# A change to a kernel

A Trainium2 kernel in raw Bass. Each change is traced through the code before it is run; then its result is given, and at the end why.

## The inputs

From the reference program:

~~~python
kernel_name = 'mk_adaln_d2_jaxref_r8_11a483'
~~~

The reference program's inputs, by name, type and shape:

~~~text
L0_attn_inputs: float32 [8, 1024, 128]
L0_attn_Wq: float32 [128, 32]
L0_attn_Wk: float32 [128, 32]
L0_attn_Wvdown: float32 [128, 32]
L0_attn_Wvup: float32 [32, 128]
L0_ffn_Wg: float32 [128, 128]
L0_ffn_bg: float32 [128]
L0_ffn_We: float32 [8, 128, 128]
L0_ffn_be: float32 [8, 128]
L0_c: float32 [8, 128]
L0_wmod: float32 [128, 768]
L1_attn_Wq: float32 [128, 128]
L1_attn_Wk: float32 [128, 128]
L1_attn_Wv: float32 [128, 128]
L1_attn_Wout: float32 [128, 128]
L1_attn_bout: float32 [128]
L1_ffn_W1: float32 [8, 512, 128]
L1_ffn_b1: float32 [8, 512]
L1_ffn_W2: float32 [8, 128, 512]
L1_ffn_b2: float32 [8, 128]
L1_c: float32 [8, 128]
L1_wmod: float32 [128, 768]
~~~

## The kernel

This version passes the check below. Parts that the changes do not touch are left out, as marked.

~~~python
import numpy as np
import concourse.bass as bass
import concourse.mybir as mybir
F32 = mybir.dt.float32
BF16 = mybir.dt.bfloat16
U32 = mybir.dt.uint32
ALU = mybir.AluOpType
ACT = mybir.ActivationFunctionType
AX = mybir.AxisListType
P = 128
B, N, C = 8, 1024, 128
T = N // P
D0 = 32
EXPERTS = 8
HEADS, DH = 16, 8
INTER = 512
KC = INTER // P
BANK = 512
HALVES = N // BANK
EPS = 1e-5
NEG = float(np.finfo(np.float32).min)
PARTS = 3
Q_PART = (0, 0, 0, 1, 1, 2)
K_PART = (0, 1, 2, 0, 1, 0)
K_MAX = 96
K_EXP = K_MAX + PARTS
GROUP = 4
GROUPS = HEADS // GROUP
SLOTS = 3
VW = DH + 1
LEAD = 3
class Semaphores:
    def __init__(self, nc, ctx):
        self.nc, self.ctx, self.made, self.value = nc, ctx, {}, {}
    def mark(self, name, by):
        if name not in self.made:
            self.made[name] = self.ctx.enter_context(self.nc.semaphore(name))
            self.value[name] = 0
        self.value[name] += by
        return name, self.value[name]
class Queue:
    def __init__(self, engine, sems):
        self.engine, self.sems, self.reached = engine, sems, {}
    def wait(self, *marks):
        for m in marks:
            if m is not None and self.reached.get(m[0], 0) < m[1]:
                self.reached[m[0]] = m[1]
                self.engine.wait_ge(self.sems.made[m[0]], m[1])
    def raises(self, instruction, signal, by):
        if signal is None:
            return None
        m = self.sems.mark(signal, by)
        instruction.then_inc(self.sems.made[signal], by)
        return m
    def do(self, issue, signal=None):
        return self.raises(issue(self.engine), signal, 1)
    def dma(self, out, in_, signal):
        return self.raises(self.engine.dma_start(out, in_), signal, 16)
class Bank:
    def __init__(self, view):
        self.view, self.free = view, None
class Ring:
    def __init__(self, banks):
        self.banks, self.at = banks, 0
    def take(self):
        self.at += 1
        return self.banks[(self.at - 1) % len(self.banks)]
def build(nc, ctx, x_in, Wq0, Wk0, Wvdown, Wvup, Wg, bg, We, be, c0, wmod0,
          Wq1, Wk1, Wv1, Wout, bout, W1, b1, W2, b2, c1, wmod1, consts, select, out):
    sems = Semaphores(nc, ctx)
    pe, act, dve, pool, sp = (Queue(e, sems) for e in (nc.tensor, nc.scalar, nc.vector, nc.gpsimd, nc.sync))
    def sb(name, shape, dt=F32):
        return ctx.enter_context(nc.sbuf_tensor(name, shape, dt))
    psum = [ctx.enter_context(nc.psum_tensor(f"psum{i}", [P, BANK], F32)) for i in range(8)]
    pv_psum = psum[0]
    pv_bank = Bank(pv_psum[:, :])
    ring = Ring([Bank(t[:, :]) for t in psum[1:]])
    def take():
        bank = ring.take()
        pe.wait(bank.free)
        return bank
    const_sb = sb("consts", [P, 2 * P + EXPERTS])
    ident, tril, iota8 = const_sb[:, 0:P], const_sb[:, P:2 * P], const_sb[:, 2 * P:]
    ident_bf = sb("ident_bf", [P, P], BF16)
# ... lines 85 to 88 left out
    wg, we = sb("wg", [C, C]), sb("we", [C, EXPERTS, C])
# ... lines 90 to 98 left out
    xn_f, hT_f = sb("xn_f", [P, T, C]), sb("hT_f", [C, N])
    st_f, mv_f, sm_f = sb("st_f", [P, T, 6]), sb("mv_f", [P, T, 2]), sb("sm_f", [P, 3, T])
    wv0b = sb("wv0b", [C, C])
    qk1_parts = [sb("q1_parts", [P, PARTS, N], BF16), sb("k1_parts", [P, PARTS, N], BF16)]
    qk0_parts = qk1_parts[0][0:2 * D0, :, :]
    rest = sb("rest", [P, N])
    q0_ops, k0_ops = qk1_parts[1][0:3 * D0, 0:2, :], sb("k0_ops", [3 * D0, 2, N], BF16)
    v0 = sb("v0", [P, T, C + 1])
    v0_later = sb("v0_later", [P, T - 1, C + 1])
# ... lines 108 to 110 left out
    mx0 = sb("mx0", [P, T])
    top8, idx8 = sb("top8", [P, T, 8]), sb("idx8", [P, T, 8], U32)
    eidx, eidx_f = sb("eidx", [P, T], U32), sb("eidx_f", [P, T])
    ngmx, gsum, gp = sb("ngmx", [P, T]), sb("gsum", [P, T]), sb("gp", [P, T])
    onehot = sb("onehot", [P, T, PARTS, EXPERTS], BF16)
    onehotT = sb("onehotT", [PARTS * EXPERTS, N], BF16)
    hm = sb("hm", [C, EXPERTS, P])
    q_ops = sb("q_ops", [P, SLOTS, GROUP, N], BF16)
    k_ops = sb("k_ops", [P, SLOTS, GROUP, N], BF16)
    v1 = [sb(f"v1_{i}", [P, T, HEADS, VW]) for i in range(2)]
    p_sb = [sb(f"p{i}", [P, N]) for i in range(4)]
    mx = [sb(f"row_max{i}", [P, GROUP * T, HALVES]) for i in range(2)]
    nm = sb("nm", [P, GROUP * T])
    nm_f, nm_r = sb("nm_f", [GROUP * T, P]), sb("nm_r", [GROUP * T, P])
    nm_parts = [sb(f"nm_parts{i}", [GROUP * T, PARTS, P], BF16) for i in range(2)]
    o_sb = sb("o_sb", [P, BANK])
    numer = [sb(f"numer{i}", [HEADS * DH, N]) for i in range(2)]
    sums = sb("sums", [HEADS * T, P])
    over_sums = sb("over_sums", [HEADS * DH, N])
    xn_b = sb("xn_b", [P, T, C])
    hT_b = sb("hT_b", [C, N])
    st_b, mv_b, sm_b = sb("st_b", [P, T, 6]), sb("mv_b", [P, T, 2]), sb("sm_b", [P, 3, T])
# ... lines 133 to 143 left out
    sums_dram = nc.dram_tensor("over_sums_rows", [HEADS, N], F32, kind="Internal").ap()
    parts_dram = nc.dram_tensor("parts", [2, 2, PARTS, P, N], BF16, kind="Internal").ap()
    def load(dst, src, signal="in_setup"):
        return sp.dma(dst, src, signal)
    x_loaded = {}
    def load_x(b, after=None):
        sp.wait(after)
        x_loaded[b] = sp.dma(xs[b % 4][:, :, :], x_in[b].rearrange("(t p) c -> p t c", p=P), f"in_x{b % 4}")
    load_x(0)
    for dst, src in ((const_sb[:, :], consts), (c_sb[:, 0, :], c0), (c_sb[:, 1, :], c1),
                     (wmod[0][:, :, :], wmod0.rearrange("k (j c) -> k j c", c=C)),
                     (wmod[1][:, :, :], wmod1.rearrange("k (j c) -> k j c", c=C)),
                     (wvd[:, :], Wvdown), (wvu[:, :], Wvup)):
        loaded = load(dst, src)
    loaded_first = loaded
    for dst, src in ((wqk0[:, 0:D0], Wq0), (wqk0[:, D0:], Wk0), (sel[:, :, :], select.rearrange("k (b p) -> k b p", p=P)),
                     (wg[:, :], Wg), (bg_rows[:, :], bg.partition_broadcast(P)),
                     (we[:, :, :], We.rearrange("e c f -> c e f")), (be_f[:, :], be),
                     (w_nat[:, 0, :], Wq1), (w_nat[:, 1, :], Wk1), (w_nat[:, 2, :], Wv1), (w_nat[:, 3, :], Wout),
                     (bout_rows[:, :], bout.partition_broadcast(P)),
                     (b1_nat[:, :], b1.rearrange("g (k o) -> (g k) o", o=P)), (b2_sb[:, :], b2)):
        loaded_rest = load(dst, src, "in_rest")
    load_x(1)
    k_zero = pool.do(lambda e: e.memset(k_ops[:, :, :, :].bitcast(F32), 0.0), "pool")
    mh_ready = dve.do(lambda e: e.memset(minus_half[:, :], -0.5), "dve")
    pv_bank.free = dve.do(lambda e: e.memset(pv_psum[:, :], 0.0), "dve")
    v0_ones = dve.do(lambda e: e.memset(v0[:, :, C:C + 1], 1.0), "dve")
    q_zero = dve.do(lambda e: e.memset(q_ops[:, :, :, :].bitcast(F32), 0.0), "dve")
    for v in v1:
        v1_ones = dve.do(lambda e, v=v: e.memset(v[:, :, :, DH:VW], 1.0), "dve")
    dve.wait(k_zero)
    k_ready = dve.do(lambda e: e.memset(k_ops[K_MAX:K_EXP, :, :, :], 1.0), "dve")
    act.wait(loaded_first)
    m = act.do(lambda e: e.activation(c_e[:, :, :], c_sb[:, :, :], ACT.Exp, scale=-1.0), "act")
    dve.wait(m)
    m = dve.do(lambda e: e.tensor_scalar(c_e[:, :, :], c_e[:, :, :], 1.0, None, ALU.add), "dve")
    dve.wait(m)
    m = dve.do(lambda e: e.reciprocal(c_e[:, :, :], c_e[:, :, :]), "dve")
    dve.wait(m)
    m = dve.do(lambda e: e.tensor_tensor(c_e[:, :, :], c_e[:, :, :], c_sb[:, :, :], op=ALU.mult), "dve")
    ident_ready = dve.do(lambda e: e.tensor_copy(ident_bf[:, :], ident), "dve")
    bank = take()
# ... lines 186 to 190 left out
    bank = take()
# ... lines 192 to 198 left out
    dve.do(lambda e, v=mod_view: e.tensor_copy(modT[:, :, 0::2, :], v[:, :, 0::2, :]), "dve")
    mod_ready = bank.free = dve.do(lambda e, v=mod_view: e.tensor_scalar(
        modT[:, :, 1::2, :], v[:, :, 1::2, :], 1.0, None, ALU.add), "dve")
    bank = take()
# ... lines 203 to 208 left out
    dve.do(lambda e, v=gate_view: e.tensor_scalar(gate_s, v, 0.0, 2.0, ALU.is_ge, ALU.mult), "dve")
# ... lines 210 to 217 left out
    bank = take()
# ... lines 219 to 221 left out
    bank = take()
# ... lines 223 to 226 left out
    act.wait(loaded_rest)
    wqk0_ready = act.do(lambda e: e.mul(wqk0[:, 0:D0], wqk0[:, 0:D0], D0 ** -0.5), "act")
    pe.wait(loaded_rest)
    bank = take()
    for j in range(4):
        m = pe.do(lambda e, j=j, v=bank.view: e.transpose(v[:, j * P:(j + 1) * P], w_nat[:, j, :], ident), "pe")
    act.wait(m)
    act.do(lambda e, v=bank.view: e.mul(wT1[:, 0:2, :], v[:, 0:2 * P].rearrange("p (j h) -> p j h", h=P), DH ** -0.25), "act")
    wT1_ready = bank.free = act.do(lambda e, v=bank.view: e.copy(
        wT1[:, 2:4, :], v[:, 2 * P:].rearrange("p (j h) -> p j h", h=P)), "act")
    bank = take()
    m = pe.do(lambda e, v=bank.view: e.transpose(v[:, 0:B * KC], b1_nat[:, :], ident[0:B * KC, 0:B * KC]), "pe")
    act.wait(m)
    b1T_ready = bank.free = act.do(lambda e, v=bank.view: e.copy(b1T[:, :], v[:, 0:B * KC]), "act")
    dve.wait(loaded_rest)
    m = dve.do(lambda e: e.tensor_copy(be_parts[:, 0, :], be_f[:, :]), "dve")
    dve.wait(m)
    m = dve.do(lambda e: e.tensor_tensor(be_r[:, :], be_f[:, :], be_parts[:, 0, :], op=ALU.subtract), "dve")
    dve.wait(m)
    m = dve.do(lambda e: e.tensor_copy(be_parts[:, 1, :], be_r[:, :]), "dve")
    dve.wait(m)
    m = dve.do(lambda e: e.tensor_tensor(be_parts[:, 2, :], be_r[:, :], be_parts[:, 1, :], op=ALU.subtract), "dve")
    sp.wait(m)
    for j in range(PARTS):
        be3_ready = sp.dma(be3[j * EXPERTS:(j + 1) * EXPERTS, :], be_parts[:, j, :], "be3")
    def normalize(src, ready, xn, xn_free, st, mv, sm):
        dve.wait(*ready)
        for t in range(T):
            m = dve.do(lambda e, t=t: e.bn_stats(st[:, t, :], src[:, t, :]), "dve")
            if t % 2:
                yield 0.25
        dve.wait(m)
        for t in range(T):
            m = dve.do(lambda e, t=t: e.bn_aggr(mv[:, t, :], st[:, t, :]), "dve")
        yield 0.25
        pool.wait(m, mh_ready)
        pool.do(lambda e: e.tensor_scalar(sm[:, 0, :], mv[:, :, 0], -1.0, 0.0, ALU.mult, ALU.add), "pool")
        m = pool.do(lambda e: e.tensor_scalar(sm[:, 1, :], mv[:, :, 1], 1.0, EPS, ALU.mult, ALU.add), "pool")
        pool.wait(m)
        m = pool.do(lambda e: e.tensor_tensor(sm[:, 2, :], sm[:, 1, :], minus_half[:, :], op=ALU.pow), "pool")
        pool.wait(m, xn_free)
        for t in range(T):
            m = pool.do(lambda e, t=t: e.tensor_scalar(
                xn[:, t, :], src[:, t, :], sm[:, 0, t:t + 1], sm[:, 2, t:t + 1], ALU.add, ALU.mult), "pool")
        for _ in range(4):
            yield 0.4
        return m
    def to_channels(xn, xn_ready, hT, hT_free, block, which, b):
        pe.wait(xn_ready, mod_ready)
        for half in range(HALVES):
            bank = take()
            for j in range(4):
                m = pe.do(lambda e, t=4 * half + j, o=bank.view[:, j * P:(j + 1) * P]: e.transpose(
                    o, xn[:, t, :], ident), "pe" if j == 3 else None)
            act.wait(m, hT_free, mod_ready)
            r = bank.free = act.do(lambda e, half=half, v=bank.view: e.activation(
                hT[:, half * BANK:(half + 1) * BANK], v, ACT.Identity,
                scale=modT[:, block, which + 1, b:b + 1], bias=modT[:, block, which, b:b + 1]), "act")
            yield 0.3
        return r, m
    state = {"hT_f": None, "xn_f": None, "rest": None, "wv0b": None, "ops0": None, "v0": None, "s0": [None, None],
             "p0T": [None, None], "onehotT": None, "hm": [None, None], "parts1": [None, None],
             "hT_b": wv0_ready, "xn_b": None, "over_sums": None, "w12": None, "qk0": None,
             "parts_read": [None, None]}
    gates_ready, qkv_ready, v1_ready, x2_ready = {}, {}, {}, {}
    gates_done, v1_done = {-3: None, -2: None, -1: None}, {-2: None, -1: None}
    numer_done, sums_done = {-2: gate_ready, -1: gate_ready}, {-1: None}
    def split_parts(parts, r, ready, rows):
        pool.wait(ready)
        m = pool.do(lambda e: e.tensor_tensor(r[0:rows, :], r[0:rows, :], parts[0:rows, 0, :], op=ALU.subtract), "pool")
        pool.wait(m)
        m = pool.do(lambda e: e.tensor_scalar(parts[0:rows, 1, :], r[0:rows, :], 1.0, 0.0, ALU.mult, ALU.add), "pool")
        pool.wait(m)
        return pool.do(lambda e: e.tensor_tensor(parts[0:rows, 2, :], r[0:rows, :], parts[0:rows, 1, :], op=ALU.subtract), "pool")
    def front(b):
        x, gate = xs[b % 4], gates[b % 3]
        bank = take()
        pe.wait(gate_ready, loaded_rest)
        m = pe.do(lambda e, v=bank.view: e.matmul(v, sel[:, b, :], gate_sb[:, :, :].rearrange("p j c -> p (j c)"),
                                                  start=True, stop=True), "pe")
        act.wait(m, gates_done[b - 3])
        gates_ready[b] = bank.free = act.do(lambda e, v=bank.view: e.copy(gate[:, :, :].rearrange("p j c -> p (j c)"), v), "act")
        pool.wait(gates_ready[b], wv0_ready, state["wv0b"])
        wv0b_ready = pool.do(lambda e: e.tensor_tensor(wv0b[:, :], wv0[:, :], gate[:, 0, :], op=ALU.mult), "pool")
        yield 0.5
        xn_ready = yield from normalize(x, [x_loaded[b]], xn_f, state["xn_f"], st_f, mv_f, sm_f)
        hT_ready, state["xn_f"] = yield from to_channels(xn_f, xn_ready, hT_f, state["hT_f"], 0, 0, b)
        for half in range(HALVES):
            cols = slice(half * BANK, (half + 1) * BANK)
            bank = take()
            pe.wait(hT_ready, wqk0_ready)
            m = pe.do(lambda e, cols=cols, v=bank.view: e.matmul(v[0:2 * D0, :], wqk0[:, :], hT_f[:, cols], start=True, stop=True), "pe")
            act.wait(m, state["qk0"], state["parts1"][0])
            act.do(lambda e, cols=cols, v=bank.view: e.copy(qk0_parts[:, 0, cols], v[0:2 * D0, :]), "act")
            act.wait(state["rest"])
            m = bank.free = act.do(lambda e, cols=cols, v=bank.view: e.copy(rest[0:2 * D0, cols], v[0:2 * D0, :]), "act")
            yield 0.5
        m = state["rest"] = split_parts(qk0_parts, rest, m, 2 * D0)
        sp.wait(m, state["ops0"], state["parts1"][1])
        lo, hi = qk0_parts[0:D0, :, :], qk0_parts[D0:2 * D0, :, :]
        for dst, src in ((q0_ops[0:D0, :, :], lo[:, 0:2, :]), (q0_ops[D0:2 * D0, 0, :], lo[:, 1, :]),
                         (q0_ops[D0:2 * D0, 1, :], lo[:, 0, :]), (q0_ops[2 * D0:, :, :], lo[:, 0:3:2, :]),
                         (k0_ops[0:D0, :, :], hi[:, 0:2, :]), (k0_ops[D0:2 * D0, :, :], hi[:, 0:2, :]),
                         (k0_ops[2 * D0:, 0, :], hi[:, 2, :]), (k0_ops[2 * D0:, 1, :], hi[:, 0, :])):
            ops0_ready = state["qk0"] = sp.dma(dst, src, "first_block_ops")
        yield 0.5
        for half in range(HALVES):
# ... lines 334 to 352 left out
        def scores(i):
            s, n = s0[i % 2], (i + 1) * P
            pool.wait(state["s0"][i % 2])
            if i < T - 1:
                marks = [pool.do(lambda e: e.memset(s[:, 0:P], NEG), "pool")]
            else:
                marks = []
            for c in range(0, n, BANK):
                w = min(BANK, n - c)
                bank = take()
                pe.wait(ops0_ready)
                for half in range(2):
                    m = pe.do(lambda e, half=half, c=c, w=w, v=bank.view: e.matmul(
                        v[:, 0:w], q0_ops[:, half, i * P:(i + 1) * P], k0_ops[:, half, c:c + w],
                        start=half == 0, stop=half == 1), "pe" if half else None)
                state["ops0"] = m
                act.wait(m, state["s0"][i % 2])
                m = bank.free = act.do(lambda e, c=c, w=w, v=bank.view: e.copy(s[:, P + c:P + c + w], v[:, 0:w]), "act")
                yield 0.3
            pool.wait(m)
            marks.append(pool.do(lambda e: e.tensor_tensor(s[:, n:n + P], s[:, n:n + P], tril, op=ALU.mult), "pool"))
            s_ready[i] = marks
        def softmax(i):
            s, n = s0[i % 2], (i + 1) * P
            dve.wait(*s_ready[i], state["rest"])
            m = dve.do(lambda e: e.tensor_scalar(rest[:, 0:n], s[:, P:P + n], 0.0, NEG, ALU.is_equal, ALU.mult), "dve")
            if n > BANK:
                yield 0.3
            dve.wait(m)
            m = dve.do(lambda e: e.tensor_tensor_reduce(
                out=s[:, P:P + n], in0=s[:, P:P + n], in1=rest[:, 0:n], scale=1.0, scalar=NEG,
                op0=ALU.add, op1=ALU.max, accum_out=mx0[:, i:i + 1]), "dve")
            state["rest"] = m
            if n > BANK:
                yield 0.3
            dve.wait(m)
            m = dve.do(lambda e: e.tensor_scalar(nm0[:, i:i + 1], mx0[:, i:i + 1], -1.0, None, ALU.mult), "dve")
            first = P if i == T - 1 else 0
            act.wait(m, *s_ready[i])
            p_ready[i] = act.do(lambda e: e.activation(s[:, first:P + n], s[:, first:P + n], ACT.Exp, bias=nm0[:, i:i + 1]), "act")
# ... lines 393 to 408 left out
        def times_v(i):
# ... lines 410 to 422 left out
            bank.free = dve.do(lambda e: e.scalar_tensor_tensor(
                x[:, i, :], o[:, 0:C], rs0[:, i:i + 1], x[:, i, :], ALU.mult, ALU.add), "dve")
            yield 0.22 * (i + 2)
            return bank.free
        for n in range(T + 3):
            if n >= 3:
                x1_ready = yield from times_v(n - 3)
            if 2 <= n < T + 2:
                yield from transpose_p(n - 2)
            if 1 <= n < T + 1:
                yield from softmax(n - 1)
            if n < T:
                yield from scores(n)
        xn_ready = yield from normalize(x, [x1_ready], xn_f, state["xn_f"], st_f, mv_f, sm_f)
        hT_ready, state["xn_f"] = yield from to_channels(xn_f, xn_ready, hT_f, state["hT_f"], 0, 2, b)
        logits = xn_f
        for half in range(HALVES):
            bank = take()
            pe.wait(hT_ready, loaded_rest)
            for j in range(4):
                t = 4 * half + j
                m = pe.do(lambda e, t=t, o=bank.view[:, j * C:(j + 1) * C]: e.matmul(
                    o, hT_f[:, t * P:(t + 1) * P], wg[:, :], start=True, stop=True), "pe" if j == 3 else None)
            dve.wait(m, state["xn_f"], loaded_rest)
            lg = bank.free = dve.do(lambda e, half=half, v=bank.view: e.tensor_tensor(
                logits[:, 4 * half:4 * half + 4, :], v.rearrange("p (t c) -> p t c", c=C),
# ... lines 449 to 482 left out
        bank = take()
        pe.wait(oh_ready, ident_ready)
        ohT = bank.view.bitcast(BF16)
        for t in range(T):
            m = pe.do(lambda e, t=t: e.transpose(ohT[0:PARTS * EXPERTS, t * P:(t + 1) * P],
                                                 onehot[:, t, :, :].rearrange("p r e -> p (r e)"), ident_bf[:, :]),
                      "pe" if t == T - 1 else None)
        act.wait(m, state["onehotT"])
        ohT_ready = bank.free = act.do(lambda e: e.copy(onehotT[:, :], ohT[0:PARTS * EXPERTS, :]), "act")
        yield 0.5
        picked = xn_f
        for t in range(T):
            for quad in range(EXPERTS // 4):
                bank = take()
                for j in range(4):
                    m = pe.do(lambda e, k=4 * quad + j, o=bank.view[:, j * P:(j + 1) * P]: e.matmul(
                        o, onehot[:, t, 0, k:k + 1].broadcast_to([P, P]), ident_bf[:, :], start=True, stop=True),
                        "pe" if j == 3 else None)
                dve.wait(m, state["hm"][quad])
                hm_ready = bank.free = dve.do(lambda e, quad=quad, t=t, v=bank.view: e.tensor_tensor(
                    hm[:, 4 * quad:4 * quad + 4, :], v.rearrange("p (k q) -> p k q", q=P),
                    hT_f[:, t * P:(t + 1) * P].unsqueeze(1).broadcast_to([C, 4, P]), op=ALU.mult), "dve")
                yield 0.35
            bank = take()
            o = bank.view[:, 0:C]
            pe.wait(ohT_ready, be3_ready)
            pe.do(lambda e, t=t: e.matmul(o, onehotT[:, t * P:(t + 1) * P], be3[:, :], start=True, stop=False))
            pe.wait(hm_ready)
            for k in range(EXPERTS):
                m = pe.do(lambda e, k=k: e.matmul(o, hm[:, k, :], we[:, k, :], start=False, stop=k == EXPERTS - 1),
                          "pe" if k % 4 == 3 else None)
                if k % 4 == 3:
                    state["hm"][k // 4] = m
            act.wait(m, gp_ready, exp_done)
            r = bank.free = act.do(lambda e, t=t: e.activation(picked[:, t, :], o, ACT.Relu, scale=gp[:, t:t + 1]), "act")
            yield 1.0
            if t % 4 == 3:
                tiles = slice(t - 3, t + 1)
                pool.wait(r)
                g = pool.do(lambda e, tiles=tiles: e.tensor_tensor(
                    picked[:, tiles, :], picked[:, tiles, :], gate[:, 1, :].unsqueeze(1).broadcast_to([P, 4, C]), op=ALU.mult), "pool")
                pool.wait(g)
                x2 = pool.do(lambda e, tiles=tiles: e.tensor_tensor(x[:, tiles, :], x[:, tiles, :], picked[:, tiles, :], op=ALU.add), "pool")
        state["hT_f"] = state["onehotT"] = m
        state["xn_f"] = x2
        yield 0.5
        xn_ready = yield from normalize(x, [x2], xn_f, state["xn_f"], st_f, mv_f, sm_f)
        x2_ready[b] = xn_ready
        hT_ready, state["xn_f"] = yield from to_channels(xn_f, xn_ready, hT_f, state["hT_f"], 1, 0, b)
        rests = (rest, xn_f[:, :, :].rearrange("p t c -> p (t c)"))
        for w, parts in enumerate(qk1_parts):
            r = rests[w]
            for half in range(HALVES):
# ... lines 536 to 538 left out
                m = pe.do(lambda e, w=w, cols=cols, v=bank.view: e.matmul(v, wT1[:, w, :], hT_f[:, cols], start=True, stop=True), "pe")
                act.wait(m, state["parts1"][w], state["ops0"] if w else state["qk0"])
                act.do(lambda e, cols=cols, v=bank.view, parts=parts: e.copy(parts[:, 0, cols], v), "act")
                act.wait(state["rest"] if w == 0 else state["xn_f"])
                m = bank.free = act.do(lambda e, cols=cols, v=bank.view, r=r: e.copy(r[:, cols], v), "act")
                yield 0.5
            m = split_parts(parts, r, m, P)
            if w == 0:
                state["rest"] = m
            else:
                state["xn_f"] = m
            sp.wait(m, state["parts_read"][b % 2])
            state["parts1"][w] = sp.dma(parts_dram[b % 2, w].rearrange("r p n -> p r n"), parts[:, :, :], f"parts{w}")
        qkv_ready[b] = list(state["parts1"])
        for half in range(HALVES):
            bank = take()
            for j in range(4):
                t = 4 * half + j
                m = pe.do(lambda e, t=t, o=bank.view[:, j * P:(j + 1) * P]: e.matmul(
                    o, hT_f[:, t * P:(t + 1) * P], wT1[:, 2, :], start=True, stop=True), "pe" if j == 3 else None)
            act.wait(m, v1_done[b - 2])
            v1_ready[b] = bank.free = act.do(lambda e, half=half, v=bank.view: e.copy(
                v1[b % 2][:, 4 * half:4 * half + 4, :, 0:DH], v.rearrange("p (t h d) -> p t h d", t=4, d=DH)), "act")
            yield 0.5
        state["hT_f"] = m
    slot_free, ops_ready, m_ready = [None] * SLOTS, {}, {}
    def load_operands(g):
        b, slot, h0 = g // GROUPS, g % SLOTS, (g % GROUPS) * GROUP
        sp.wait(*qkv_ready[b], slot_free[slot], q_zero, k_ready)
        for w, (ops, which) in enumerate(((q_ops, Q_PART), (k_ops, K_PART))):
            for r, part in enumerate(which):
                src = parts_dram[b % 2, w, part, h0 * DH:(h0 + GROUP) * DH, :].rearrange("(h d) n -> d h n", d=DH)
                ops_ready[g] = sp.dma(ops[r * DH:(r + 1) * DH, slot, :, :], src, f"operands{slot}")
        state["parts_read"][b % 2] = ops_ready[g]
    mx_free = [None, None]
    mx_ready = {}
    def maxima(pair):
        g = pair // 2
        slot = g % SLOTS
        for hh in range(2):
            h = 2 * (pair % 2) + hh
# ... lines 580 to 592 left out
    def subtract_maxima(g):
        parts, slot = nm_parts[g % 2], g % SLOTS
        dve.wait(mx_ready[g], nm_free[0])
        mx_free[g % 2] = m = dve.do(lambda e: e.tensor_reduce(nm[:, :], mx[g % 2][:, :, :], axis=AX.X, op=ALU.max, negate=True), "dve")
        yield 0.5
        bank = take()
        pe.wait(m)
        nm_free[0] = m = pe.do(lambda e: e.transpose(bank.view[0:GROUP * T, 0:P], nm[:, :], ident), "pe")
        act.wait(m, nm_parts_free[g % 2], nm_free[1])
        hi = act.do(lambda e: e.copy(parts[:, 0, :], bank.view[0:GROUP * T, 0:P]), "act")
        bank.free = m = act.do(lambda e: e.copy(nm_f[:, :], bank.view[0:GROUP * T, 0:P]), "act")
        yield 0.5
        pool.wait(m, hi)
        m = pool.do(lambda e: e.tensor_tensor(nm_r[:, :], nm_f[:, :], parts[:, 0, :], op=ALU.subtract), "pool")
        pool.wait(m)
        m = pool.do(lambda e: e.tensor_scalar(parts[:, 1, :], nm_r[:, :], 1.0, 0.0, ALU.mult, ALU.add), "pool")
        pool.wait(m)
        nm_free[1] = m = pool.do(lambda e: e.tensor_tensor(parts[:, 2, :], nm_r[:, :], parts[:, 1, :], op=ALU.subtract), "pool")
        sp.wait(m)
        for j in range(PARTS):
            dst = q_ops[K_MAX + j:K_MAX + j + 1, slot, :, :].rearrange("o h (i q) -> o (h i) q", q=P)
            m_ready[g] = nm_parts_free[g % 2] = sp.dma(dst, parts[:, j, :], f"maxima{g % 2}")
        yield 0.5
# ... lines 616 to 618 left out
    exps = {}
    def score_step(step, hh):
        pair, kb = divmod(step, T)
        g = pair // 2
        slot, h = g % SLOTS, 2 * (pair % 2) + hh
# ... lines 624 to 632 left out
        if kb == T - 1 and pair % 2 and hh:
            slot_free[slot] = m
    def value_step(step):
        pair, kb = divmod(step, T)
        b, hp = divmod(pair, HEADS // 2)
        v = v1[b % 2]
        if kb == 0:
            pe.wait(pv_bank.free, v1_ready[b], v1_ones)
        pe.wait(exps[step, 0], exps[step, 1])
        for hh in range(2):
            buf = (2 * step + hh) % 4
# ... lines 644 to 649 left out
        if kb < T - 1:
            return
        if hp == HEADS // 2 - 1:
            v1_done[b] = m
        act.wait(m, o_free[0])
        pv_bank.free = m = act.do(lambda e: e.copy(o_sb[:, :], pv_psum[:, :]), "act")
        sp.wait(m, numer_done[b - 2], sums_done[b - 1])
        for hh in range(2):
            for half in range(HALVES):
                q, r = 32 * (2 * hh + half), (2 * hp + hh) * DH
                sp.dma(numer[b % 2][r:r + DH, half * BANK:(half + 1) * BANK], o_sb[q:q + DH, :], "attention_out")
                row = (2 * hp + hh) * T + half * T // HALVES
                o_free[0] = out_ready[b] = sp.dma(sums[row:row + T // HALVES, :],
                                                  o_sb[q + DH:q + DH + 1, :].rearrange("o (i q) -> o i q", q=P), "attention_out")
    stored = {}
    def back_weights(b):
        gate = gates[b % 3]
        sp.wait(state["w12"], wT1_ready, gate_ready)
        sp.dma(w1_sb[:, :, :], W1[b].rearrange("(k o) c -> o k c", o=P), "in_w12")
        w12 = sp.dma(w2_sb[:, :], W2[b], "in_w12")
        pool.wait(gates_ready[b], wT1_ready, state["woutb"])
        pool.do(lambda e: e.tensor_tensor(woutb[:, :], wT1[:, 3, :], gate[:, 2, :], op=ALU.mult), "pool")
        wb = pool.do(lambda e: e.tensor_tensor(boutb[:, :], bout_rows[:, :], gate[:, 2, :], op=ALU.mult), "pool")
        yield 0.5
        bank = take()
        pe.wait(w12)
        for j in range(KC):
            m = pe.do(lambda e, j=j, o=bank.view[:, j * P:(j + 1) * P]: e.transpose(o, w2_sb[:, j * P:(j + 1) * P], ident),
                      "pe" if j == KC - 1 else None)
        act.wait(m, state["w12"])
        m = bank.free = act.do(lambda e, v=bank.view: e.copy(w2T[:, :, :].rearrange("p k c -> p (k c)"), v), "act")
        yield 0.5
        bank = take()
        pe.wait(m, b1T_ready)
        v = bank.view[:, 0:2 * C]
        for j in range(KC):
            pe.do(lambda e, j=j: e.matmul(v[:, 0:C], w1_sb[:, j, :], w2T[:, j, :], start=j == 0, stop=j == KC - 1))
        for j in range(KC):
            col = b1T[:, b * KC + j:b * KC + j + 1].broadcast_to([P, P])
            pe.do(lambda e, j=j, col=col: e.matmul(v[:, C:2 * C], col, w2T[:, j, :], start=j == 0, stop=False))
        state["w12"] = m = pe.do(lambda e: e.matmul(v[:, C:2 * C], sel[:, b, :], b2_sb[:, :], start=False, stop=True), "pe")
        dve.wait(m, gates_ready[b], state["wff"])
        wff_ready = bank.free = dve.do(lambda e: e.tensor_tensor(
            wff[:, :, :], v.rearrange("p (j c) -> p j c", c=C), gate[:, 3, :].unsqueeze(1).broadcast_to([P, 2, C]), op=ALU.mult), "dve")
        gates_done[b] = wff_ready
        yield 0.5
        return wb, wff_ready
    def rows(tile):
        return tile.unsqueeze(1).broadcast_to([P, T, C])
    def back(b):
        x = xs[b % 4]
        for _ in range(3):
            yield 0.5
        dve.wait(out_ready[b])
        m = dve.do(lambda e: e.reciprocal(sums[:, :], sums[:, :]), "dve")
        sp.wait(m)
        m = sums_done[b] = sp.dma(sums_dram.rearrange("h (i q) -> (h i) q", q=P), sums[:, :], "over_sums_out")
        yield 0.5
        sp.wait(m, state["over_sums"])
        spread = sp.dma(over_sums[:, :], sums_dram.unsqueeze(1).broadcast_to([HEADS, DH, N]), "over_sums_in")
        wb, wff_ready = yield from back_weights(b)
        a = numer[b % 2]
        for half in range(HALVES):
            cols = slice(half * BANK, (half + 1) * BANK)
            pool.wait(out_ready[b], spread)
            aT_ready = pool.do(lambda e: e.tensor_tensor(a[:, cols], a[:, cols], over_sums[:, cols], op=ALU.mult), "pool")
        pool.wait(wb, x2_ready[b])
        xb = pool.do(lambda e: e.tensor_tensor(x[:, :, :], x[:, :, :], rows(boutb[:, :]), op=ALU.add), "pool")
        yield 0.5
        for half in range(HALVES):
            bank = take()
            pe.wait(aT_ready, wb)
            for j in range(4):
                t = 4 * half + j
                m = pe.do(lambda e, t=t, o=bank.view[:, j * C:(j + 1) * C]: e.matmul(
                    o, a[:, t * P:(t + 1) * P], woutb[:, :], start=True, stop=True), "pe" if j == 3 else None)
            dve.wait(m, xb)
            x3 = bank.free = dve.do(lambda e, half=half, v=bank.view: e.tensor_tensor(
                x[:, 4 * half:4 * half + 4, :], v.rearrange("p (t c) -> p t c", c=C), x[:, 4 * half:4 * half + 4, :], op=ALU.add), "dve")
            yield 0.5
        numer_done[b] = state["woutb"] = m
        state["over_sums"] = aT_ready
        xn_ready = yield from normalize(x, [x3], xn_b, state["xn_b"], st_b, mv_b, sm_b)
        pool.wait(wff_ready, xn_ready)
        xb = pool.do(lambda e: e.tensor_tensor(x[:, :, :], x[:, :, :], rows(wff[:, 1, :]), op=ALU.add), "pool")
        hT_ready, state["xn_b"] = yield from to_channels(xn_b, xn_ready, hT_b, state["hT_b"], 1, 2, b)
        for half in range(HALVES):
            bank = take()
            pe.wait(hT_ready, wff_ready)
            for j in range(4):
                t = 4 * half + j
                m = pe.do(lambda e, t=t, o=bank.view[:, j * C:(j + 1) * C]: e.matmul(
                    o, hT_b[:, t * P:(t + 1) * P], wff[:, 0, :], start=True, stop=True), "pe" if j == 3 else None)
            dve.wait(m, xb)
            y = bank.free = dve.do(lambda e, half=half, v=bank.view: e.tensor_tensor(
                x[:, 4 * half:4 * half + 4, :], v.rearrange("p (t c) -> p t c", c=C), x[:, 4 * half:4 * half + 4, :], op=ALU.add), "dve")
            yield 0.5
        state["hT_b"] = state["wff"] = m
        sp.wait(y)
        stored[b] = sp.dma(out[b].rearrange("(t p) c -> p t c", p=P), x[:, :, :], f"out{b % 2}")
    state["woutb"] = state["wff"] = None
    for _ in front(0):
        pass
    load_x(2)
    done, now = {"front": 0}, [0]
    FRONT_FROM = -T * HEADS // 4
    def fronts():
        for b in range(1, B):
            while now[0] < FRONT_FROM + (b - 1) * T * HEADS // 2:
                yield 1.0
            yield from front(b)
            done["front"] = b
    def backs(b):
        yield from back(b)
        if b + 4 < B:
            load_x(b + 4, stored[b])
    beside = []
    PAIRS = B * HEADS // 2
    FRONT_COST = 55.0
    def advance(share):
        for job in list(beside):
            job[2] += job[1] * share
            while job[2] > 0:
                cost = next(job[0], None)
                if cost is None:
                    beside.remove(job)
                    break
                job[2] -= cost
    fronts_job = [fronts(), FRONT_COST / 64, 0.0]
    beside.append(fronts_job)
    load_x(3)
    max_steps = None
    for step in range(-LEAD * T, PAIRS * T + 1):
        pair, kb = divmod(step, T)
        now[0] = step
        lead = pair + LEAD
# ... lines 786 to 792 left out
        if step < 0 or step > PAIRS * T - 1:
            mains = [lambda: None] * 4
        else:
            mains = [lambda: score_step(step, 0), lambda: score_step(step, 1), lambda: None, lambda: None]
        if step > 0:
            mains[2] = lambda: value_step(step - 1)
        for n in range(4):
            if lead < PAIRS:
                next(max_steps, None)
            mains[n]()
            advance(0.25)
        if lead < PAIRS and kb == T - 1 and lead % 2:
            next(max_steps, None)
            beside.append([subtract_maxima(lead // 2), 0.5, 0.0])
        if step > 0 and step % (T * HEADS // 2) == 0:
            b = step // (T * HEADS // 2) - 1
            beside.append([backs(b), 0.5, 0.0])
    for job in list(beside):
        for _ in job[0]:
            pass
    sp.wait(*stored.values(), *state["parts1"])
NAMES = ["L0_attn_inputs", "L0_attn_Wq", "L0_attn_Wk", "L0_attn_Wvdown", "L0_attn_Wvup", "L0_ffn_Wg", "L0_ffn_bg",
         "L0_ffn_We", "L0_ffn_be", "L0_c", "L0_wmod", "L1_attn_Wq", "L1_attn_Wk", "L1_attn_Wv", "L1_attn_Wout",
         "L1_attn_bout", "L1_ffn_W1", "L1_ffn_b1", "L1_ffn_W2", "L1_ffn_b2", "L1_c", "L1_wmod"]
def kernel(**inputs):
    from contextlib import ExitStack
    import concourse.bacc as bacc
    from concourse.bass_utils import run_bass_kernel_spmd
# ... lines 821 to 825 left out
    args = [nc.dram_tensor(f"in_{n}", a.shape, mybir.dt.from_np(a.dtype), kind="ExternalInput").ap() for n, a in arrays.items()]
    out = nc.dram_tensor("out", (B, N, C), F32, kind="ExternalOutput").ap()
# ... lines 828 to 832 left out
~~~

## The check

Each version is built for the chip and then run in the instruction-level simulator with its race detector on. The run must end, and the outputs must be finite and agree with the reference within bounds. A version can fail by a data race, a semaphore race, a deadlock, NaN or inf, wrong values, a read of memory that it has not written, or a refusal by the build. The simulator fills memory that was never written with NaN and refuses most reads of bytes that still belong to an earlier tile.

## Change 1, to the kernel above

~~~diff
--- before.py
+++ after.py
@@ -69,6 +69,7 @@
           Wq1, Wk1, Wv1, Wout, bout, W1, b1, W2, b2, c1, wmod1, consts, select, out):
     sems = Semaphores(nc, ctx)
     pe, act, dve, pool, sp = (Queue(e, sems) for e in (nc.tensor, nc.scalar, nc.vector, nc.gpsimd, nc.sync))
+    engines = {"dve": dve, "pool": pool}
     def sb(name, shape, dt=F32):
         return ctx.enter_context(nc.sbuf_tensor(name, shape, dt))
     psum = [ctx.enter_context(nc.psum_tensor(f"psum{i}", [P, BANK], F32)) for i in range(8)]
@@ -114,7 +115,7 @@
     ngmx, gsum, gp = sb("ngmx", [P, T]), sb("gsum", [P, T]), sb("gp", [P, T])
     onehot = sb("onehot", [P, T, PARTS, EXPERTS], BF16)
     onehotT = sb("onehotT", [PARTS * EXPERTS, N], BF16)
-    hm = sb("hm", [C, EXPERTS, P])
+    hm = [sb(f"hm{i}", [C, EXPERTS, P]) for i in range(2)]
     q_ops = sb("q_ops", [P, SLOTS, GROUP, N], BF16)
     k_ops = sb("k_ops", [P, SLOTS, GROUP, N], BF16)
     v1 = [sb(f"v1_{i}", [P, T, HEADS, VW]) for i in range(2)]
@@ -164,15 +165,8 @@
                      (b1_nat[:, :], b1.rearrange("g (k o) -> (g k) o", o=P)), (b2_sb[:, :], b2)):
         loaded_rest = load(dst, src, "in_rest")
     load_x(1)
-    k_zero = pool.do(lambda e: e.memset(k_ops[:, :, :, :].bitcast(F32), 0.0), "pool")
     mh_ready = dve.do(lambda e: e.memset(minus_half[:, :], -0.5), "dve")
-    pv_bank.free = dve.do(lambda e: e.memset(pv_psum[:, :], 0.0), "dve")
     v0_ones = dve.do(lambda e: e.memset(v0[:, :, C:C + 1], 1.0), "dve")
-    q_zero = dve.do(lambda e: e.memset(q_ops[:, :, :, :].bitcast(F32), 0.0), "dve")
-    for v in v1:
-        v1_ones = dve.do(lambda e, v=v: e.memset(v[:, :, :, DH:VW], 1.0), "dve")
-    dve.wait(k_zero)
-    k_ready = dve.do(lambda e: e.memset(k_ops[K_MAX:K_EXP, :, :, :], 1.0), "dve")
     act.wait(loaded_first)
     m = act.do(lambda e: e.activation(c_e[:, :, :], c_sb[:, :, :], ACT.Exp, scale=-1.0), "act")
     dve.wait(m)
@@ -238,6 +232,13 @@
     m = pe.do(lambda e, v=bank.view: e.transpose(v[:, 0:B * KC], b1_nat[:, :], ident[0:B * KC, 0:B * KC]), "pe")
     act.wait(m)
     b1T_ready = bank.free = act.do(lambda e, v=bank.view: e.copy(b1T[:, :], v[:, 0:B * KC]), "act")
+    pv_bank.free = dve.do(lambda e: e.memset(pv_psum[:, :], 0.0), "dve")
+    for v in v1:
+        v1_ones = dve.do(lambda e, v=v: e.memset(v[:, :, :, DH:VW], 1.0), "dve")
+    k_zero = pool.do(lambda e: e.memset(k_ops[:, :, :, :].bitcast(F32), 0.0), "pool")
+    q_zero = pool.do(lambda e: e.memset(q_ops[:, :, :, :].bitcast(F32), 0.0), "pool")
+    pool.wait(k_zero)
+    k_ready = pool.do(lambda e: e.memset(k_ops[K_MAX:K_EXP, :, :, :], 1.0), "pool")
     dve.wait(loaded_rest)
     m = dve.do(lambda e: e.tensor_copy(be_parts[:, 0, :], be_f[:, :]), "dve")
     dve.wait(m)
@@ -249,7 +250,7 @@
     sp.wait(m)
     for j in range(PARTS):
         be3_ready = sp.dma(be3[j * EXPERTS:(j + 1) * EXPERTS, :], be_parts[:, j, :], "be3")
-    def normalize(src, ready, xn, xn_free, st, mv, sm):
+    def normalize(src, ready, xn, xn_free, st, mv, sm, on="pool"):
         dve.wait(*ready)
         for t in range(T):
             m = dve.do(lambda e, t=t: e.bn_stats(st[:, t, :], src[:, t, :]), "dve")
@@ -264,11 +265,11 @@
         m = pool.do(lambda e: e.tensor_scalar(sm[:, 1, :], mv[:, :, 1], 1.0, EPS, ALU.mult, ALU.add), "pool")
         pool.wait(m)
         m = pool.do(lambda e: e.tensor_tensor(sm[:, 2, :], sm[:, 1, :], minus_half[:, :], op=ALU.pow), "pool")
-        pool.wait(m, xn_free)
+        engines[on].wait(m, xn_free)
         for t in range(T):
-            m = pool.do(lambda e, t=t: e.tensor_scalar(
-                xn[:, t, :], src[:, t, :], sm[:, 0, t:t + 1], sm[:, 2, t:t + 1], ALU.add, ALU.mult), "pool")
-        for _ in range(4):
+            m = engines[on].do(lambda e, t=t: e.tensor_scalar(
+                xn[:, t, :], src[:, t, :], sm[:, 0, t:t + 1], sm[:, 2, t:t + 1], ALU.add, ALU.mult), on)
+        for _ in range(5):
             yield 0.4
         return m
     def to_channels(xn, xn_ready, hT, hT_free, block, which, b):
@@ -291,15 +292,17 @@
     gates_ready, qkv_ready, v1_ready, x2_ready = {}, {}, {}, {}
     gates_done, v1_done = {-3: None, -2: None, -1: None}, {-2: None, -1: None}
     numer_done, sums_done = {-2: gate_ready, -1: gate_ready}, {-1: None}
-    def split_parts(parts, r, ready, rows):
-        pool.wait(ready)
-        m = pool.do(lambda e: e.tensor_tensor(r[0:rows, :], r[0:rows, :], parts[0:rows, 0, :], op=ALU.subtract), "pool")
-        pool.wait(m)
-        m = pool.do(lambda e: e.tensor_scalar(parts[0:rows, 1, :], r[0:rows, :], 1.0, 0.0, ALU.mult, ALU.add), "pool")
-        pool.wait(m)
-        return pool.do(lambda e: e.tensor_tensor(parts[0:rows, 2, :], r[0:rows, :], parts[0:rows, 1, :], op=ALU.subtract), "pool")
+    def split_parts(parts, r, ready, rows, on):
+        q = engines[on]
+        q.wait(ready)
+        m = q.do(lambda e: e.tensor_tensor(r[0:rows, :], r[0:rows, :], parts[0:rows, 0, :], op=ALU.subtract), on)
+        q.wait(m)
+        m = q.do(lambda e: e.tensor_scalar(parts[0:rows, 1, :], r[0:rows, :], 1.0, 0.0, ALU.mult, ALU.add), on)
+        q.wait(m)
+        return q.do(lambda e: e.tensor_tensor(parts[0:rows, 2, :], r[0:rows, :], parts[0:rows, 1, :], op=ALU.subtract), on)
     def front(b):
         x, gate = xs[b % 4], gates[b % 3]
+        on = "dve" if b == 0 else "pool"
         bank = take()
         pe.wait(gate_ready, loaded_rest)
         m = pe.do(lambda e, v=bank.view: e.matmul(v, sel[:, b, :], gate_sb[:, :, :].rearrange("p j c -> p (j c)"),
@@ -309,7 +312,7 @@
         pool.wait(gates_ready[b], wv0_ready, state["wv0b"])
         wv0b_ready = pool.do(lambda e: e.tensor_tensor(wv0b[:, :], wv0[:, :], gate[:, 0, :], op=ALU.mult), "pool")
         yield 0.5
-        xn_ready = yield from normalize(x, [x_loaded[b]], xn_f, state["xn_f"], st_f, mv_f, sm_f)
+        xn_ready = yield from normalize(x, [x_loaded[b]], xn_f, state["xn_f"], st_f, mv_f, sm_f, on)
         hT_ready, state["xn_f"] = yield from to_channels(xn_f, xn_ready, hT_f, state["hT_f"], 0, 0, b)
         for half in range(HALVES):
             cols = slice(half * BANK, (half + 1) * BANK)
@@ -321,7 +324,7 @@
             act.wait(state["rest"])
             m = bank.free = act.do(lambda e, cols=cols, v=bank.view: e.copy(rest[0:2 * D0, cols], v[0:2 * D0, :]), "act")
             yield 0.5
-        m = state["rest"] = split_parts(qk0_parts, rest, m, 2 * D0)
+        m = state["rest"] = split_parts(qk0_parts, rest, m, 2 * D0, on)
         sp.wait(m, state["ops0"], state["parts1"][1])
         lo, hi = qk0_parts[0:D0, :, :], qk0_parts[D0:2 * D0, :, :]
         for dst, src in ((q0_ops[0:D0, :, :], lo[:, 0:2, :]), (q0_ops[D0:2 * D0, 0, :], lo[:, 1, :]),
@@ -433,7 +436,7 @@
                 yield from softmax(n - 1)
             if n < T:
                 yield from scores(n)
-        xn_ready = yield from normalize(x, [x1_ready], xn_f, state["xn_f"], st_f, mv_f, sm_f)
+        xn_ready = yield from normalize(x, [x1_ready], xn_f, state["xn_f"], st_f, mv_f, sm_f, on)
         hT_ready, state["xn_f"] = yield from to_channels(xn_f, xn_ready, hT_f, state["hT_f"], 0, 2, b)
         logits = xn_f
         for half in range(HALVES):
@@ -491,28 +494,32 @@
         ohT_ready = bank.free = act.do(lambda e: e.copy(onehotT[:, :], ohT[0:PARTS * EXPERTS, :]), "act")
         yield 0.5
         picked = xn_f
-        for t in range(T):
+        hm_ready = {}
+        def mask(t):
             for quad in range(EXPERTS // 4):
                 bank = take()
                 for j in range(4):
                     m = pe.do(lambda e, k=4 * quad + j, o=bank.view[:, j * P:(j + 1) * P]: e.matmul(
                         o, onehot[:, t, 0, k:k + 1].broadcast_to([P, P]), ident_bf[:, :], start=True, stop=True),
                         "pe" if j == 3 else None)
-                dve.wait(m, state["hm"][quad])
-                hm_ready = bank.free = dve.do(lambda e, quad=quad, t=t, v=bank.view: e.tensor_tensor(
-                    hm[:, 4 * quad:4 * quad + 4, :], v.rearrange("p (k q) -> p k q", q=P),
+                dve.wait(m, state["hm"][t % 2])
+                hm_ready[t, quad] = bank.free = dve.do(lambda e, quad=quad, v=bank.view: e.tensor_tensor(
+                    hm[t % 2][:, 4 * quad:4 * quad + 4, :], v.rearrange("p (k q) -> p k q", q=P),
                     hT_f[:, t * P:(t + 1) * P].unsqueeze(1).broadcast_to([C, 4, P]), op=ALU.mult), "dve")
                 yield 0.35
+        yield from mask(0)
+        for t in range(T):
+            if t < T - 1:
+                yield from mask(t + 1)
             bank = take()
             o = bank.view[:, 0:C]
             pe.wait(ohT_ready, be3_ready)
             pe.do(lambda e, t=t: e.matmul(o, onehotT[:, t * P:(t + 1) * P], be3[:, :], start=True, stop=False))
-            pe.wait(hm_ready)
             for k in range(EXPERTS):
-                m = pe.do(lambda e, k=k: e.matmul(o, hm[:, k, :], we[:, k, :], start=False, stop=k == EXPERTS - 1),
-                          "pe" if k % 4 == 3 else None)
-                if k % 4 == 3:
-                    state["hm"][k // 4] = m
+                pe.wait(hm_ready[t, k // 4])
+                m = pe.do(lambda e, k=k, t=t: e.matmul(o, hm[t % 2][:, k, :], we[:, k, :], start=False, stop=k == EXPERTS - 1),
+                          "pe" if k == EXPERTS - 1 else None)
+            state["hm"][t % 2] = m
             act.wait(m, gp_ready, exp_done)
             r = bank.free = act.do(lambda e, t=t: e.activation(picked[:, t, :], o, ACT.Relu, scale=gp[:, t:t + 1]), "act")
             yield 1.0
@@ -526,7 +533,7 @@
         state["hT_f"] = state["onehotT"] = m
         state["xn_f"] = x2
         yield 0.5
-        xn_ready = yield from normalize(x, [x2], xn_f, state["xn_f"], st_f, mv_f, sm_f)
+        xn_ready = yield from normalize(x, [x2], xn_f, state["xn_f"], st_f, mv_f, sm_f, on)
         x2_ready[b] = xn_ready
         hT_ready, state["xn_f"] = yield from to_channels(xn_f, xn_ready, hT_f, state["hT_f"], 1, 0, b)
         rests = (rest, xn_f[:, :, :].rearrange("p t c -> p (t c)"))
@@ -542,7 +549,7 @@
                 act.wait(state["rest"] if w == 0 else state["xn_f"])
                 m = bank.free = act.do(lambda e, cols=cols, v=bank.view, r=r: e.copy(r[:, cols], v), "act")
                 yield 0.5
-            m = split_parts(parts, r, m, P)
+            m = split_parts(parts, r, m, P, on)
             if w == 0:
                 state["rest"] = m
             else:
@@ -564,8 +571,9 @@
     slot_free, ops_ready, m_ready = [None] * SLOTS, {}, {}
     def load_operands(g):
         b, slot, h0 = g // GROUPS, g % SLOTS, (g % GROUPS) * GROUP
-        sp.wait(*qkv_ready[b], slot_free[slot], q_zero, k_ready)
+        sp.wait(slot_free[slot], q_zero, k_ready)
         for w, (ops, which) in enumerate(((q_ops, Q_PART), (k_ops, K_PART))):
+            sp.wait(qkv_ready[b][w])
             for r, part in enumerate(which):
                 src = parts_dram[b % 2, w, part, h0 * DH:(h0 + GROUP) * DH, :].rearrange("(h d) n -> d h n", d=DH)
                 ops_ready[g] = sp.dma(ops[r * DH:(r + 1) * DH, slot, :, :], src, f"operands{slot}")
@@ -661,12 +669,14 @@
                 row = (2 * hp + hh) * T + half * T // HALVES
                 o_free[0] = out_ready[b] = sp.dma(sums[row:row + T // HALVES, :],
                                                   o_sb[q + DH:q + DH + 1, :].rearrange("o (i q) -> o i q", q=P), "attention_out")
-    stored = {}
+    stored, weights = {}, {}
     def back_weights(b):
         gate = gates[b % 3]
         sp.wait(state["w12"], wT1_ready, gate_ready)
         sp.dma(w1_sb[:, :, :], W1[b].rearrange("(k o) c -> o k c", o=P), "in_w12")
         w12 = sp.dma(w2_sb[:, :], W2[b], "in_w12")
+        for _ in range(3):
+            yield 0.5
         pool.wait(gates_ready[b], wT1_ready, state["woutb"])
         pool.do(lambda e: e.tensor_tensor(woutb[:, :], wT1[:, 3, :], gate[:, 2, :], op=ALU.mult), "pool")
         wb = pool.do(lambda e: e.tensor_tensor(boutb[:, :], bout_rows[:, :], gate[:, 2, :], op=ALU.mult), "pool")
@@ -692,8 +702,8 @@
         wff_ready = bank.free = dve.do(lambda e: e.tensor_tensor(
             wff[:, :, :], v.rearrange("p (j c) -> p j c", c=C), gate[:, 3, :].unsqueeze(1).broadcast_to([P, 2, C]), op=ALU.mult), "dve")
         gates_done[b] = wff_ready
-        yield 0.5
-        return wb, wff_ready
+        weights[b] = wb, wff_ready
+        yield 0.5
     def rows(tile):
         return tile.unsqueeze(1).broadcast_to([P, T, C])
     def back(b):
@@ -707,7 +717,7 @@
         yield 0.5
         sp.wait(m, state["over_sums"])
         spread = sp.dma(over_sums[:, :], sums_dram.unsqueeze(1).broadcast_to([HEADS, DH, N]), "over_sums_in")
-        wb, wff_ready = yield from back_weights(b)
+        wb, wff_ready = weights[b]
         a = numer[b % 2]
         for half in range(HALVES):
             cols = slice(half * BANK, (half + 1) * BANK)
@@ -729,7 +739,7 @@
             yield 0.5
         numer_done[b] = state["woutb"] = m
         state["over_sums"] = aT_ready
-        xn_ready = yield from normalize(x, [x3], xn_b, state["xn_b"], st_b, mv_b, sm_b)
+        xn_ready = yield from normalize(x, [x3], xn_b, state["xn_b"], st_b, mv_b, sm_b, "dve" if b == B - 1 else "pool")
         pool.wait(wff_ready, xn_ready)
         xb = pool.do(lambda e: e.tensor_tensor(x[:, :, :], x[:, :, :], rows(wff[:, 1, :]), op=ALU.add), "pool")
         hT_ready, state["xn_b"] = yield from to_channels(xn_b, xn_ready, hT_b, state["hT_b"], 1, 2, b)
@@ -765,10 +775,12 @@
             load_x(b + 4, stored[b])
     beside = []
     PAIRS = B * HEADS // 2
-    FRONT_COST = 55.0
+    FRONT_COST = 57.0
+    FAST = 1.5
+    WEIGHTS_AT = 44
     def advance(share):
         for job in list(beside):
-            job[2] += job[1] * share
+            job[2] += job[1] * share * (FAST if now[0] < 0 else 1)
             while job[2] > 0:
                 cost = next(job[0], None)
                 if cost is None:
@@ -804,6 +816,8 @@
         if lead < PAIRS and kb == T - 1 and lead % 2:
             next(max_steps, None)
             beside.append([subtract_maxima(lead // 2), 0.5, 0.0])
+        if step > 0 and step % (T * HEADS // 2) == WEIGHTS_AT:
+            beside.append([back_weights(step // (T * HEADS // 2)), 0.4, 0.0])
         if step > 0 and step % (T * HEADS // 2) == 0:
             b = step // (T * HEADS // 2) - 1
             beside.append([backs(b), 0.5, 0.0])
~~~

### Trace

1. The hunks, in order.
- `engines` maps "dve" and "pool" to their queues.
- `hm` becomes two SBUF buffers `[C, EXPERTS, P]` fp32, one more 4096 bytes a partition.
- The memsets of `k_ops`, `pv_psum`, `q_ops`, `v1` leave the top and return after `b1T_ready`; `q_zero` and `k_ready` move from VectorE to GpSimd.
- `normalize` issues the `xn` writes on `engines[on]` and yields five times.
- `split_parts` runs on `engines[on]`.
- `front` sets `on` to "dve" for b = 0 and passes it to three `normalize` and both `split_parts` calls.
- `mask(t)` fills `hm[t % 2]` one tile ahead; `state["hm"]` is indexed by buffer.
- `load_operands` waits for `qkv_ready[b][w]` per operand.
- `back_weights` becomes its own job at step 64·b + 44, with three more yields; `back` reads `weights[b]`.
- `back` normalizes on "dve" for b = 7.
- `FRONT_COST` 57, `FAST` 1.5 before step 0.

2. Moved memsets. The removed `dve.wait(k_zero)` is replaced by `pool.wait(k_zero)` before the write of `k_ops[96:99]`. `q_ops` and `k_ops` are first written by DMA after `sp.wait(slot_free[slot], q_zero, k_ready)`. `pv_bank.free` and `v1_ones` are still awaited in `value_step` at `kb == 0`. `pv_psum` stays on VectorE, so GpSimd touches only SBUF, starting at partition 0 or 96. The ones in `v1` occupy column `DH`, the ScalarE copies columns `0:DH`.

3. `normalize` on VectorE. It reads `sm[:, 0]` and `sm[:, 2]`, both written by GpSimd. `engines[on].wait(m, xn_free)` takes the mark of the `pow`, and GpSimd itself waited on the count that covers the `sm[:, 0]` write. Both pointer scalars are fp32 and start at partition 0. `src` was awaited by `dve.wait(*ready)` on the same queue. Does the next call overwrite `sm_f` under these reads? Call 2 and call 3 of `front(0)` write `sm` after `pool.wait(m, mh_ready)`, with `m` a `bn_aggr` mark that counts past the `xn` writes on "dve". The same wait orders `front(1)`.

4. Writers of `x` after a VectorE `normalize`. In `times_v`, VectorE writes `x` in place after reading it in call 1; by then `softmax` has executed `dve.wait(m)` on later "dve" counts. The GpSimd add `x2` follows `pool.wait(r)`, whose chain runs ScalarE, TensorE, `hT_ready`, `xn_ready`. In `back(0)`, `pool.wait(wb, x2_ready[b])` now carries a "dve" mark, and in `back(7)` `pool.wait(wff_ready, xn_ready)` does likewise.

5. `split_parts` on VectorE. Inputs are fp32 `r` and bf16 `parts`, both from partition 0, so both SBUF inputs share a quadrant. `q.wait(ready)` is the second ScalarE copy, whose count includes the copy into `parts[:, 0]`. The returned mark feeds `state["rest"]`, `state["xn_f"]` and `sp.wait(m, ...)` under whichever name it has.

6. `mask`. Order of issue: mask(0) writes `hm[0]`; trip t = 0 runs mask(1) into `hm[1]`, then the experts read `hm[0]` and set `state["hm"][0]`; trip 1 runs mask(2), whose `dve.wait(m, state["hm"][0])` is that mark. Trip 6 runs mask(7) against the mark of trip 5; trip 7 has no mask. `front(b+1)` mask(0) and mask(1) wait on trips 6 and 7. Only matmul k = 7 signals; the Trainium skill, "TensorE: Matmul & The Clock Gate", states that matmuls complete in program order, so it covers k = 0..6. Reads wait `hm_ready[t, k // 4]`. Each bank gets its `bank.free` before the yield, so the seven-bank ring is never handed out unread. `state["hT_f"] = m` is the trip-7 mark, behind `hm_ready[7, 1]`, the last VectorE read of `hT_f`. No wait names a later instruction, so no cycle forms.

7. Space. The growth is 4 KiB a partition; several allocations are left out, so the total cannot be formed.

8. `load_operands`. The q loads read `parts_dram[b % 2, 0]` after mark "parts0", the k loads `[b % 2, 1]` after "parts1". Each reads only its own `w`, and `state["parts_read"]` is the last of the twelve DMAs.

9. Schedule of the new job. Rate 0.4 gives 0.1 a quarter step, and a piece is issued whenever the credit turns positive: pieces at quarters 1, 6, 11, 16, 21, 26 after step 44. Piece 6 sets `weights[b]` near step 51, before `backs(b)` is appended at 64(b+1). For b = 7, step 492 lies in the loop and `backs(7)` starts at 512. `back(b-1)` starts at 64b at rate 0.5 and costs 1.5 + 0.5 + 0.5 + 1.0 + 3.25 + 0.6 + 1.0 = 8.35, about 17 steps. So `state["woutb"]`, `state["wff"]` hold the marks of `back(b-1)` by step 44.

10. Gates. `front(b)` reads `gates_done[b - 3]`; `front(3)` begins no earlier than step −32 + 128 = 96, after step 51. Does `gates_done[b] = wff_ready` still cover every reader of the gate? GpSimd reads `gate[:, 2]` in `woutb` and `wb`. The printed waits before `wff_ready` name `m`, `gates_ready[b]`, `state["wff"]`, none on "pool". In the old order the same holds, but `gates_done[b]` is a count on "dve", and between piece 4 and piece 6 lie ten quarter steps of a running front. The writer `front(b+3)` also first takes a bank and waits on TensorE far later, and TensorE by then has executed `pe.wait(aT_ready, wb)` of `back(b)` only if that was issued earlier: `back(b)` starts at 64(b+1), `front(b+3)` at 64(b+2) − 32 or later. `back(b)` is complete at about 64(b+1) + 17, so TensorE has waited on `wb` before the gate matmul, and `act.wait(m, ...)` inherits it.

11. `woutb`, `boutb`, `wff`. The `woutb` write waits `state["woutb"]`; `boutb` was last read by GpSimd in `xb`, which VectorE awaited, and later `pool.wait(m, mh_ready)` on a `bn_aggr` mark brings that back to GpSimd. `wff[:, 1]` is read by the second `xb`; `dve.wait(m, xb)` precedes the next `wff` write on that queue. "in_w12": both DMAs are awaited at the full count by `pe.wait(w12)`, and the next pair waits `state["w12"]`. The banks in pieces 5 and 6 are freed before their yields.

12. Pace of the fronts. A front gains three yields of 0.4, 1.2 in cost, and the rate rises by 2 per 64 steps, so fronts finish no later than before. `front(1)` starts at once at step −24 and with `FAST` gains 24 × 1.5 × 57/64 ≈ 32 by step 0, then 0.89 a step; its operands are needed near step 40. The lines that call `load_operands`, and parts of `kernel`, `maxima`, `score_step`, `times_v`, `transpose_p`, `value_step`, are left out. Interleaving shifts are absorbed by marks in `state`; `parts_dram` parity is guarded by `state["parts_read"]`, and `front(b+2)` starts at 64(b+1) − 32 and writes it near its end, after the loads of batch b were issued.

13. Weighing. No printed line shows an unordered access, an unwritten read or a cycle. The riskiest new access is the write of `hm[t % 2]` one tile ahead, closed by `dve.wait(m, state["hm"][t % 2])`; next is the gate rewrite of step 10, closed through `pe.wait(aT_ready, wb)`. The space total stays unformed. The version is expected to pass.

Verdict before the run: it passes the check (chance of passing: 72 in 100).

### Result

The version failed with a data race.

~~~text
RaceCondition: Serialization hazard (Pool instruction with Q7 core 6 writing SBUF partitions 96-111 then Pool instruction with Q7 core 0 writing SBUF partitions 96-111): the earlier instruction is Pool instruction #6 and engine Pool is only synchronized with Pool instructions through #5 when the current instruction issues; two Q7 cores both reading, or both writing, the same 16 SBUF partitions at the same time can corrupt data and hang the Pool engine (seen on trn2 hardware). Make the Pool engine wait for the earlier instruction's completion before it issues the current one.
Earlier instruction:
I-138 :  PL Memset out=[dt.float32@q_ops_set:[[6144, 128], [1, 6144]]] mode=Const constant=0  update:S[pool]++1
Current instruction:
I-140 :  PL Memset wait:S[pool]>=1 out=[dt.bfloat16@k_ops_set+1179648:[[12288, 3], [1, 12288]]] mode=Const constant=16256  update:S[pool]++1
~~~

## Trying a fix

The message pairs two Pool memsets: I-138, instruction #6, is `q_zero` and raises `pool` to 2; I-140 is `k_ready` and waits only for `pool` >= 1, the mark of `k_zero`. Pool cores are counted from the operand's start partition. Core 6 of `q_zero`, from partition 0, writes 96-111; core 0 of `k_ready`, from `K_MAX` = 96, writes in that same block. Change 1 put both memsets on GpSimd. `k_ready` must wait for `q_zero`, count 2, which also covers `k_zero`. The same slip follows: the next printed Pool instruction, the `wv0b` multiply, starts at partition 0, so its core 6 reads and writes 96-111. Its waits name no mark behind `k_ready`. `pool.wait(k_ready)` directly after the memset protects whatever Pool issues next.

~~~diff
--- before.py
+++ after.py
@@ -238,6 +238,7 @@
     k_zero = pool.do(lambda e: e.memset(k_ops[:, :, :, :].bitcast(F32), 0.0), "pool")
     q_zero = pool.do(lambda e: e.memset(q_ops[:, :, :, :].bitcast(F32), 0.0), "pool")
-    pool.wait(k_zero)
+    pool.wait(q_zero)
     k_ready = pool.do(lambda e: e.memset(k_ops[K_MAX:K_EXP, :, :, :], 1.0), "pool")
+    pool.wait(k_ready)
     dve.wait(loaded_rest)
     m = dve.do(lambda e: e.tensor_copy(be_parts[:, 0, :], be_f[:, :]), "dve")
~~~

Both neighbours of the partition-96 memset are now separated from it by counts on `pool`, 2 before and the count of `k_ready` after. Each wait names an increment already issued on the same queue, so no cycle arises, and no buffer grows. The printed Pool operands that follow start at partition 0. What remains is a second fault hidden by this early stop, in the moved weights job, `mask` or left-out lines; a pass is likelier. Chance of passing: 80 in 100.

The patched version passed the check.

The run confirms that the patched version is free of the reported race and meets the check in the simulator; it was not run on a chip. The patch cures the fault. It gives up the overlap of the `k_ready` memset with its neighbours on GpSimd, while all three memsets stay where the change put them. No run tested the trailing `pool.wait(k_ready)` alone, so the need for it rests on the core numbering.

## Why change 1 failed

The rule that decides the case comes from the message: two Q7 cores must not both read, or both write, the same 16 partitions at once, even in different tensors. The Trainium skill, "GPSIMD Engine Reference", agrees that consecutive Pool instructions are no barrier between cores. Before the change, `q_zero` and `k_ready` ran on VectorE, so no printed Pool instruction there started off partition 0. This pair was not run on a chip.

The trace in hindsight. Step 2 went wrong. It says "The removed `dve.wait(k_zero)` is replaced by `pool.wait(k_zero)`" and notes that GpSimd starts "at partition 0 or 96", then turns to `v1`. It checked only the earlier writer of the same tensor and looked at neither neighbour on the queue: `q_zero` before `k_ready`, and the `wv0b` multiply after it.

The skill's warning that Pool instructions overlap across cores was a reason to test both pairs.

Step 13, "No printed line shows an unordered access", is therefore false. The counts of steps 9, 10 and 12 (8.35, step 51, step 96, about 32) recount correctly.

To carry over. When a change moves an instruction to GpSimd, count the Q7 cores of each operand from its start partition. Where an earlier GpSimd instruction has a different core that reads the same 16 partitions as a read of the moved one, or writes the same 16 partitions as a write of it, in any tensor, check that a wait orders the moved instruction after the earlier one's completion. Then check the GpSimd instructions that follow it in the same way. Instructions whose operands give those partitions to the same core need no such wait for this hazard.
